# A change to a kernel

A Trainium2 kernel in raw Bass. Each change is traced through the code before it is run; then its result is given, and at the end why.

## The inputs

From the reference program:

~~~python
kernel_name = 'mk_prb_d1_jaxref_r4_78d7f6'
_drawn_inputs = setup_inputs
def setup_inputs(seed: int=0):
    np.random.seed(seed)
    _w = jnp.asarray
    def _L0_attn_setup():
        import jax, jax.numpy as jnp
        import numpy as np
        D_MODEL = 256
        D_STATE = 16
        D_CONV = 4
        EXPAND = 2
        D_INNER = D_MODEL * EXPAND
        B_SZ = 2
        SEQ = 1024
        key = jax.random.key(seed)
        ks = jax.random.split(key, 11)
        rn = lambda i, shape, scale=1.0: jax.random.normal(ks[i], shape, jnp.float32) * scale
        return {'x': rn(0, (B_SZ, SEQ, D_MODEL)), 'W_in': rn(1, (D_MODEL, D_INNER), D_MODEL ** (-0.5)), 'b_in': rn(2, (D_INNER,), 0.01), 'conv_w': rn(3, (D_INNER, 1, D_CONV), 0.1), 'conv_b': rn(4, (D_INNER,), 0.01), 'A': rn(5, (D_STATE, D_STATE), 0.1), 'Bp': rn(6, (D_STATE,)), 'Cp': rn(7, (D_STATE,)), 'Dp': rn(8, (1,)), 'W_out': rn(9, (D_INNER, D_MODEL), D_INNER ** (-0.5)), 'b_out': rn(10, (D_MODEL,), 0.01)}
    _L0_attn_in = _L0_attn_setup()
    def _L0_ffn_setup():
        import jax, jax.numpy as jnp
        import numpy as np
        NUM_HEADS = 16
        TOP_K = 2
        key = jax.random.key(seed)
        ks = jax.random.split(key, 5)
        B, S, D, E = (4, 512, 256, 8)
        scale = 0.02
        return {'x': jax.random.normal(ks[0], (B, S, D), dtype=jnp.float32), 'W_qkv': jax.random.normal(ks[1], (D, 3 * D), dtype=jnp.float32) * scale, 'b_qkv': jnp.zeros((3 * D,), dtype=jnp.float32), 'W_gate': jax.random.normal(ks[2], (D, E), dtype=jnp.float32) * scale, 'b_gate': jnp.zeros((E,), dtype=jnp.float32), 'W_experts': jax.random.normal(ks[3], (E, D, D), dtype=jnp.float32) * scale, 'b_experts': jnp.zeros((E, D), dtype=jnp.float32)}
    _L0_ffn_in = _L0_ffn_setup()
    _d = {'L0_attn_x': _L0_attn_in['x'], 'L0_attn_W_in': _L0_attn_in['W_in'], 'L0_attn_b_in': _L0_attn_in['b_in'], 'L0_attn_conv_w': _L0_attn_in['conv_w'], 'L0_attn_conv_b': _L0_attn_in['conv_b'], 'L0_attn_A': _L0_attn_in['A'], 'L0_attn_Bp': _L0_attn_in['Bp'], 'L0_attn_Cp': _L0_attn_in['Cp'], 'L0_attn_Dp': _L0_attn_in['Dp'], 'L0_attn_W_out': _L0_attn_in['W_out'], 'L0_attn_b_out': _L0_attn_in['b_out'], 'L0_ffn_W_qkv': _L0_ffn_in['W_qkv'], 'L0_ffn_b_qkv': _L0_ffn_in['b_qkv'], 'L0_ffn_W_gate': _L0_ffn_in['W_gate'], 'L0_ffn_b_gate': _L0_ffn_in['b_gate'], 'L0_ffn_W_experts': _L0_ffn_in['W_experts'], 'L0_ffn_b_experts': _L0_ffn_in['b_experts']}
    _x0 = _d['L0_attn_x']
    _d['L0_attn_x'] = jax.random.normal(jax.random.fold_in(jax.random.key(seed), 1), (8, 512, 256), dtype=_x0.dtype)
    del _x0
    return _d
def setup_inputs(seed=0):
    import zlib
    import numpy as np
    out = dict(_drawn_inputs(seed))
    spreads = {'L0_ffn_b_qkv': (0.0, 0.1),
     'L0_ffn_b_gate': (0.0, 0.273),
     'L0_ffn_b_experts': (0.0, 0.361)}
    factors = {'L0_attn_b_in': 8.0, 'L0_attn_b_out': 6.082, 'L0_ffn_W_qkv': 4.433}
    for name, (base, spread) in spreads.items():
        noise = np.random.default_rng([zlib.crc32(name.encode()), seed]).standard_normal(out[name].shape)
        drawn = base * np.exp(spread * noise) if base else spread * noise
        out[name] = jnp.asarray(drawn.astype(out[name].dtype))
    for name, factor in factors.items():
        out[name] = (out[name] * factor).astype(out[name].dtype)
    return out
~~~

## The kernel

This version passes the check below. Parts that the changes do not touch are left out, as marked.

~~~python
from collections import namedtuple
from contextlib import ExitStack
import concourse.bass as bass
from concourse import mybir
F32 = mybir.dt.float32
F32R = mybir.dt.float32r
ALU = mybir.AluOpType
ACT = mybir.ActivationFunctionType
AX = mybir.AxisListType
NB = 8
NG = 4 * NB
# ... lines 12 to 36 stand in the diff
    todo = [(k, b, i) for b in range(NB) for k, i in WANTED if b == 0 or k not in "GB"]
    todo = sorted((u for u in todo if u not in at), key=lambda u: 32 * u[1] + WANTED[u[0], u[2]])
    def after(key, k):
# ... lines 40 to 68 stand in the diff
            spent -= COST["X"]
        g, rest = divmod(t - LAG - 9, 8)
        if rest == 0 and 0 <= g < NG:
            row.append(("P", g // 4, g))
            spent -= COST["P"]
        while spent > 0:
            k = next((k for k, u in enumerate(todo) if soonest(*u) <= t), None)
            if k is None:
                break
            u = todo.pop(k)
            for u in [u, ("Z", u[1], 1)] if u[0] == "Z" else [u]:
                row.append(u)
                at[u] = t
                spent -= COST[u[0]]
            if u[0] == "Z":
                todo.remove(u)
            if u[0] == "Y" and u[2] == 3:
                xh[u[1] + 1] = max(ln[u[1] + 1] + 5, t + 1)
                ln[u[1] + 2] = max(32 * u[1] + 64 - 29, xh[u[1] + 1] + 1)
    assert not todo, todo
    for b in range(NB):
        assert max(at["Q", b, 0], at["Q", b, 1]) < 32 * b - 5 + 5 * (b == 0)
        assert max(at["Q", b, 2], at["Q", b, 3]) < 32 * b + 11
        assert b == 0 or at["C", b - 1, 0] < at["V", b, 3] + 6
        assert b < 2 or at["M", b - 2, 15] < at["V", b, 3] + 6
        assert b == 0 or xh[b - 1] + 3 < ln[b] + 5 and at["T", b - 1, 1] < ln[b] + 3
    units, n, item, uses, frees, held = {}, 0, 0, [0] * 3, [0] * 3, [None] * 3
    used, free = [-9] * 3, [-9] * 3
    for t, row in steps.items():
        units[t] = []
        for k, (kind, b, i) in enumerate(row):
            bank = min((j for j in range(3) if free[j] <= t), key=lambda j: used[j])
            n += 1
            used[bank] = n
# ... lines 103 to 111 stand in the diff
            item += 2 * (kind in "MO")
            held[bank] = u
            units[t].append(u)
# ... lines 115 to 121 stand in the diff
        ("c", "POOL", 5), ("h0", "POOL", 5), ("h1", "POOL", 5), ("l", "DVE", 6)]
ON = {name: on for name, on, _ in GATE}
def gate_at(t, engine):
    for b in range(NB):
        for name, on, late in GATE:
            if on == engine and UNIT["V", b, 3].t + 1 + late == t:
                yield b, name
def early(t):
# ... lines 130 to 135 stand in the diff
def y_read(t):
    return [(u.b, u.i) for u in early(t) + late(t) if u.kind == "Y"]
def program(nc, x, wqk, bqk, wvg, bv, bg, win, bin_, cw, cwt, cb, A, AT_, Bp, Cp, Dp, wout, bout, wexp, bexp, out, kd, rd):
    ctx = ExitStack()
    with ctx:
        def sb(name, shape, dt=F32):
            return ctx.enter_context(nc.sbuf_tensor(name, shape, dt))
# ... lines 143 to 146 left out
        PS = [ctx.enter_context(nc.psum_tensor(f"PS{i}", [128, 512], F32)) for i in range(4)]
        OB, FB = PS[0], PS[1:4]
        SB = ctx.enter_context(nc.psum_tensor("SB", [128, 2, 512], F32))
        TB = ctx.enter_context(nc.psum_tensor("TB", [128, 2, 512], F32))
# ... lines 151 to 156 stand in the diff
            tiny = start.enter_context(nc.sbuf_tensor("tiny", [128, 4, 512], F32))
            halves = start.enter_context(nc.sbuf_tensor("halves", [128, 2, 256], F32R))
        xTh1 = sb("xTh1", [128, 2, 512], F32R)
        xTl1 = sb("xTl1", [128, 2, 512], F32R)
# ... lines 161 to 172 left out
        wouth = sb("wouth", [128, 4, 256], F32R)
        woutl = sb("woutl", [128, 4, 256], F32R)
# ... lines 175 to 178 left out
        Bt = sb("Bt", [128, 4, 512])
        V = sb("V", [128, 2, 4, 16, 17])
        acc = sb("acc", [128, 3, 4, 256])
        xn = sb("xn", [128, 4, 256])
        xh = sb("xh", [128, 1024], F32R)
        xl = sb("xl", [128, 1024], F32R)
        ys = sb("ys", [128, 2, 512])
        th = sb("th", [128, 512])
        ot = sb("ot", [128, 512])
        ident = sb("ident", [128, 128])
# ... lines 189 to 203 left out
        at = sb("at", [128, 256])
        mt = sb("mt", [128, NM, 256])
        bq = sb("bq", [128, 4])
        cwc = sb("cwc", [128, 4, 4])
        G = sb("G", [128, 6, 4, 8])
# ... lines 209 to 221 left out
        kp = ys[0:1, :, :].rearrange("p a c -> p (a c)")[:, 0:768]
        Rraw = ys[:, :, :].rearrange("p a c -> p (a c)")[:, 0:640]
        onesf = ot[:, 0:1]
        xhn = xh[:, :].rearrange("p (a c) -> p a c", a=4)
        xln = xl[:, :].rearrange("p (a c) -> p a c", a=4)
        zh = xh[:, :].rearrange("p (a c) -> p a c", a=2)
        zl = xl[:, :].rearrange("p (a c) -> p a c", a=2)
        s_w = [sem(f"w_in{i}") for i in range(8)]
        s_c = [sem(f"const_in{i}") for i in range(8)]
# ... lines 231 to 238 left out
        s_out = sem("stored")
        s_S, s_ST, s_PV = sem("S_done"), sem("ST_done"), sem("PV_done")
        s_full = [sem(f"bank_full{i}") for i in range(3)]
        s_kx, s_kr = sem("krylov_mm"), sem("response_mm")
        s_free = [sem(f"bank_free{i}") for i in range(3)]
        s_hi = [sem(f"w_hi{i}") for i in range(8)]
        s_ex, s_mh, s_ot = sem("exp_done"), sem("max_hi"), sem("ot_copied")
        s_xTh, s_V, s_qkh, s_zh = sem("xT_hi"), sem("V_copied"), sem("qk_hi"), sem("z_hi")
        s_th, s_yh, s_xh, s_mc = sem("tanh_done"), sem("y_hi"), sem("x_hi"), sem("mt_filled")
        s_pm0, s_Rh, s_bh = sem("decay_done"), sem("R_hi"), sem("b_hi")
        s_lo = [sem(f"w_lo{i}") for i in range(8)]
        s_init = sem("vector_init")
        s_mx = sem("max_done")
        s_bn, s_ag, s_ve, s_xn = sem("bn_done"), sem("aggr_done"), sem("var_done"), sem("xn_done")
        s_cv, s_y, s_rc = sem("conv_taps"), sem("y_done"), sem("recip_done")
        s_kv, s_kp, s_Rl = sem("krylov_copied"), sem("kernel_row"), sem("R_lo")
        s_bw, s_bl = sem("bias_products"), sem("b_lo")
        s_id, s_pc, s_pad, s_rs = sem("identity"), sem("pool_consts"), sem("pads"), sem("rstd_done")
        s_hp, s_wr = sem("half_power"), sem("ranks")
        s_xl, s_yl, s_mt, s_ad = sem("x_lo"), sem("y_lo"), sem("mt_added"), sem("att_added")
        s_gate = {"DVE": sem("gate_vector"), "POOL": sem("gate_pool"), "ACT": sem("gate_scalar")}
        def kp_rows(w):
            return w.rearrange("(k p) n -> p k n", p=128)
        stages = [
            (Pt[:, 0, :, :], wqk, wqkh[:, :, :], wqkl[:, :, :], 1.0),
            (Pt[:, 1, :, :].rearrange("p a c -> p (a c)")[:, 0:528].rearrange("p (k n) -> p k n", k=2), wvg,
             wvh[:, :, :], wvl[:, :, :], 1.0),
# ... lines 266 to 272 stand in the diff
        small = [
            (am[:, 0, :], A), (am[:, 1, :], AT_), (V0[:, 0:1], Bp.rearrange("(p o) -> p o", o=1)),
            (cpc[:, :], Cp.rearrange("(p o) -> p o", o=1)), (dpc[:, :], Dp.rearrange("(p o) -> p o", o=1)),
            (bq[:, :], bqk), (bgb[:, :], bg), (cwc[:, :, :], cw),
        ]
        C_A, C_AT, C_BP, C_CP, C_DP, C_BQ, C_BG, C_CW = range(8)
        def full(kind, b, i):
            u = UNIT[kind, b, i]
            return s_full[u.bank], u.use
        def freed(kind, b, i):
            u = UNIT[kind, b, i]
            return s_free[u.bank], u.frees
        def bank_read(u):
            return (s_mc, u.item + 2) if u.kind in "MO" else (s_free[u.bank], u.frees)
# ... lines 287 to 294 left out
        def half_stack(e, g, h, s):
            r, p = g % 3, 64 * (g % 2) + 32 * h
            b, half = g // 4, g % 4 // 2
            for i in (0, 1):
                e.wait_ge(*freed("Q", b, 2 * half + i))
# ... lines 300 to 310 left out
        def _(e):
            def three(P, pairs, start=True, stop=True):
                n, k, ins = 3 * len(pairs), 0, None
                for (lh, ll), (rh, rl) in pairs:
# ... lines 315 to 318 left out
            def unit(u):
                P, b, i = FB[u.bank], u.b, u.i
                if u.before is not None:
                    e.wait_ge(*bank_read(u.before))
                if u.kind == "X":
                    e.wait_ge(s_mx, 8 * i + 8)
                    if i == 0:
                        e.wait_ge(s_init, 5)
                    ins = e.transpose(P[0:72, 0:128], mx[:, i % 2, :, :].rearrange("p h c -> p (h c)"), ident[:, :])
                elif u.kind == "P":
                    e.wait_ge(s_ot, i + 1)
                    for a in range(4):
                        ins = e.transpose(P[:, 128 * a:128 * a + 128], ot[:, 128 * a:128 * a + 128], ident[:, :])
                elif u.kind == "T":
                    if b == 0:
                        e.wait_ge(s_id, 2)
                    for a in range(4):
                        if i == 0:
                            e.wait_ge(s_xn, 4 * b + a + 1)
                        ins = e.transpose(P[:, 128 * a:128 * a + 128], xn[:, a, 128 * i:128 * i + 128], ident[:, :])
                elif u.kind == "V":
                    if i == 0:
                        e.wait_ge(*freed("T", b, 1))
                        if b == 0:
                            e.wait_ge(s_lo[W_VG], 1)
# ... lines 344 to 346 left out
                elif u.kind == "Q":
                    half, w = divmod(i, 2)
                    if i == 0:
                        e.wait_ge(*freed("T", b, 1))
                        if b == 0:
                            e.wait_ge(s_lo[W_QK], 1)
# ... lines 353 to 355 left out
                elif u.kind == "Z":
                    if i == 0:
                        e.wait_ge(s_xl, 4 * b + 4)
                        if b == 0:
                            e.wait_ge(s_Rl, 1)
# ... lines 361 to 366 left out
                elif u.kind == "Y":
                    if i == 0:
                        e.wait_ge(*freed("Z", b, 1))
                        if b == 0:
                            e.wait_ge(s_lo[W_IN], 1)
# ... lines 372 to 374 left out
                elif u.kind == "C":
                    e.wait_ge(*gate_done(b, "l"))
                    for a in range(4):
                        ins = e.transpose(P[0:72, 128 * a:128 * a + 128], F(cst[:, a, :]), ident[:, :])
                elif u.kind == "M":
                    a, e2 = i % 4, i // 4
                    if b == 0 and a == 0:
                        e.wait_ge(s_lo[W_E[e2]], 1)
# ... lines 383 to 385 left out
                elif u.kind == "O":
                    half, a2 = divmod(i, 2)
                    if a2 == 0:
                        e.wait_ge(s_yl, 4 * b + 2 * half + 2)
                        if half == 0:
                            e.wait_ge(*freed("C", b, 0))
                            if b == 0:
                                e.wait_ge(s_be, 48)
                                e.wait_ge(s_lo[W_OUT], 4)
                    for a in (2 * a2, 2 * a2 + 1):
# ... lines 396 to 399 left out
                        ins = three(o, [((yh[:, 2 * half + k, ts], yl[:, 2 * half + k, ts]),
                                         (wouth[:, 2 * half + k, :], woutl[:, 2 * half + k, :])) for k in range(2)],
                                    start=(half == 1))
                elif u.kind == "G":
# ... lines 404 to 407 left out
                elif u.kind == "B":
# ... lines 409 to 412 left out
                ins.then_inc(s_full[u.bank], 1)
            def krylov(s):
# ... lines 415 to 417 left out
                if s == 0:
                    e.wait_ge(s_pm0, 2)
                    e.wait_ge(s_c[C_BP], 16)
# ... lines 421 to 453 left out
            def values(m):
                g, a = m // 4, m % 4
                e.wait_ge(s_ex, 2 * m + 2)
                if a == 0:
                    if g:
                        e.wait_ge(s_ot, g)
                    else:
                        e.wait_ge(s_init, 1)
                        e.wait_ge(s_pc, 1)
                    if g % 4 == 0:
                        e.wait_ge(s_V, 4 * (g // 4) + 4)
                for j in range(4):
# ... lines 466 to 473 stand in the diff
                if LAG <= t < STEPS + LAG:
                    turned(t - LAG)
                m, odd = divmod(t - LAG - 2, 2)
                if odd == 0 and 0 <= m < STEPS // 2:
                    values(m)
                for u in AT[t]:
                    unit(u)
# ... lines 481 to 490 stand in the diff
                stg, src, hi, lo, sc = stages[w]
                e.wait_ge(s_w[w], 16)
                e.activation(hi, stg, ACT.Copy, scale=sc).then_inc(s_hi[w], 1)
            def mt_copy(item, P, scale=None):
                if item >= NM:
                    e.wait_ge(s_mt, item - NM + 1)
                if scale is None:
                    return e.copy(mt[:, item % NM, :], P)
# ... lines 499 to 505 stand in the diff
                    if i:
                        e.wait_ge(*max_rows(i - 1))
                    e.copy(mh[:, :], P[0:16, 0:128]).then_inc(s_mh, 1)
                elif u.kind == "T":
                    if b == 1:
                        e.wait_ge(s_lo[W_E2 if i == 0 else W_E3], 1)
                    e.copy(xTh[b % 2][:, i, :], P[:, :]).then_inc(s_xTh, 1)
                elif u.kind == "V":
                    if b >= 2 and i == 0:
                        e.wait_ge(s_PV, 16 * (b - 1))
                    e.copy(V[:, b % 2, i, :, 0:16], P[:, 0:256].rearrange("p (h d) -> p h d", h=16)).then_inc(s_V, 1)
                elif u.kind == "Q":
                    half, w = divmod(i, 2)
                    g = 4 * b + 2 * half
                    if w == 0:
# ... lines 521 to 524 left out
                        else:
                            e.wait_ge(s_c[C_BQ], 16)
                    m = 2 * w + half
                    e.activation(qkh[:, w, :], P[:, :], ACT.Identity, bias=bq[:, m:m + 1]).then_inc(s_qkh, 1)
                elif u.kind == "Z":
# ... lines 530 to 535 stand in the diff
                    e.copy(cT[:, :], P[0:72, :]).then_inc(s_free[u.bank], 1)
                elif u.kind == "M":
                    a, e2 = i % 4, i // 4
# ... lines 539 to 543 left out
                elif u.kind == "O":
                    for k in range(2):
                        mt_copy(u.item + k, P[:, 256 * k:256 * k + 256]).then_inc(s_mc, 1)
                elif u.kind == "B":
                    if i == 0:
                        e.wait_ge(s_lo[W_E0], 1)
                        e.wait_ge(s_lo[W_E1], 1)
# ... lines 551 to 557 stand in the diff
                    e.wait_ge(*full("B", 0, 3))
                e.activation(th[:, :], ys[:, d % 2, :], ACT.Tanh, scale=0.5).then_inc(s_th, 1)
            def y_hi(b, d):
                e.wait_ge(s_y, 4 * b + d + 1)
                if b:
                    e.wait_ge(*full("O", b - 1, d // 2 * 2 + 1))
                elif d == 0:
                    e.wait_ge(*full("B", 0, 3))
                e.copy(yh[:, d, :], th[:, :]).then_inc(s_yh, 1)
            def x_hi(b, a):
                e.wait_ge(s_xn, 4 * b + a + 1)
                if b and a == 0:
                    e.wait_ge(*full("Y", b - 1, 3))
                e.copy(xhn[:, a, :], xn[:, a, :]).then_inc(s_xh, 1)
            def krylov(s):
# ... lines 573 to 575 left out
                if s < 8:
                    e.copy(Pm[:, (s + 1) % 2, :], P[0:16, 256:288]).then_inc(s_kv, 1)
                e.copy(V0[:, m:2 * m], P[0:16, 0:m]).then_inc(s_kv, 1)
            def at_start(t):
                if t == 0:
                    split(W_E0)
# ... lines 582 to 599 stand in the diff
            e.dma_start(stages[W_QK][0], kp_rows(wqk)).then_inc(s_w[W_QK], 16)
            for i in (C_CP, C_DP):
                e.dma_start(*small[i]).then_inc(s_c[i], 16)
            e.dma_start(stages[W_VG][0], kp_rows(wvg)).then_inc(s_w[W_VG], 16)
            e.wait_ge(s_c[C_A], 16)
            e.wait_ge(s_c[C_AT], 16)
# ... lines 606 to 609 left out
            split(W_QK)
            for t in range(-1, END + 1):
                for u in early(t):
                    unit(u)
                T = t - LAG
                if 0 <= T < STEPS:
# ... lines 616 to 623 stand in the diff
                g, rest = divmod(t - LAG - 8, 8)
                if rest == 0 and 0 <= g < NG:
                    e.wait_ge(s_PV, 4 * g + 4)
                    if g:
                        e.wait_ge(*full("P", (g - 1) // 4, g - 1))
                    else:
                        e.wait_ge(*full("G", 0, 0))
                        e.wait_ge(s_kr, 1)
                    e.copy(ot[:, :], OB[:, :]).then_inc(s_ot, 1)
                for u in late(t):
                    unit(u)
                    if t == -1:
                        if (u.kind, u.i) == ("T", 1):
# ... lines 637 to 643 stand in the diff
                            e.wait_ge(s_kp, 1)
# ... lines 645 to 653 stand in the diff
                        x_hi(b, t - XH[b])
                for b, name in gate_at(t, "ACT"):
                    e.wait_ge(*gate_done(b, "s"))
                    e.activation(G[:, 1, :, :], G[:, 0, :, :], ACT.Exp).then_inc(s_gate["ACT"], 1)
                at_start(t)
        @block.vector
        def _(e):
            def split(w):
                stg, src, hi, lo, sc = stages[w]
                e.wait_ge(s_hi[w], 1)
                if w == W_OUT:
                    for a in range(4):
                        e.scalar_tensor_tensor(out=lo[:, a, :], in0=stg[:, a, :], scalar=sc, in1=F(hi)[:, a, :],
# ... lines 667 to 695 stand in the diff
                    e.wait_ge(s_mh, i + 1)
                    ins = e.tensor_tensor(ml[:, :], P[0:16, 0:128], F(mh[:, :]), ALU.subtract)
                elif u.kind == "P":
                    return normalise(i)
                elif u.kind == "T":
                    e.wait_ge(s_xTh, 2 * b + i + 1)
                    ins = e.tensor_tensor(xTl[b % 2][:, i, :], P[:, :], F(xTh[b % 2][:, i, :]), ALU.subtract)
                elif u.kind == "V":
                    e.wait_ge(s_V, 4 * b + i + 1)
                    if i == 0:
                        if b:
                            e.wait_ge(*gate_done(b - 1, "c"))
                        else:
                            e.wait_ge(s_c[C_BG], 16)
                    ins = e.tensor_tensor(G[:, 0, i, :], P[:, 256:264], bgb[:, :], ALU.add)
                elif u.kind == "Q":
                    half, w = divmod(i, 2)
                    m = 2 * w + half
                    e.wait_ge(s_qkh, 4 * b + i + 1)
                    ins = e.scalar_tensor_tensor(out=qkl[:, w, :], in0=P[:, :], scalar=bq[:, m:m + 1],
                                                 in1=F(qkh[:, w, :]), op0=ALU.add, op1=ALU.subtract)
                elif u.kind == "Z" and i == 1:
                    for f in range(2):
                        v = UNIT["Z", b, f]
                        e.wait_ge(s_zh, 2 * b + f + 1)
# ... lines 721 to 728 stand in the diff
                    ins = e.tensor_copy(srow[:, 3:515], P[0:1, :])
                else:
                    return
                ins.then_inc(s_free[u.bank], 1)
            def normalise(g):
                u = UNIT["P", g // 4, g]
                O4 = FB[u.bank][:, :].rearrange("p (a c) -> p a c", c=32)
                e.wait_ge(s_full[u.bank], u.use)
                if g:
                    e.wait_ge(*freed("P", (g - 1) // 4, g - 1))
# ... lines 739 to 742 left out
                e.tensor_tensor(at[:, :].rearrange("p (a c) -> p a c", c=16), O4[:, :, 0:16],
                                rc[:, :].unsqueeze(2).to_broadcast([128, 16, 16]),
                                ALU.mult).then_inc(s_free[u.bank], 1)
            def gate(b, name):
                def bc(v):
                    return v.unsqueeze(2).to_broadcast([128, 4, 8])
                def after(*names):
                    for k in names:
                        e.wait_ge(*gate_done(b, k))
                src = 2 if name in ("x0", "q0") else 0
                if name == "m":
                    for a in range(4):
                        e.wait_ge(*freed("V", b, a))
                    ins = e.tensor_reduce(g4[:, 0, :], G[:, 0, :, :], AX.X, ALU.max)
                elif name == "z":
                    after("e")
                    ins = e.tensor_reduce(g4[:, 1, :], G[:, 1, :, :], AX.X, ALU.add)
                elif name == "r":
                    after("z")
                    ins = e.reciprocal(g4[:, 2, :], g4[:, 1, :])
                elif name[0] == "x":
                    after(*(("g",) if name == "x0" else ("d", "q0")))
                    ins = e.tensor_reduce(g4[:, 3, :], G[:, src, :, :], AX.X, ALU.max)
                elif name[0] == "q":
                    after("x" + name[1])
                    ins = e.tensor_tensor(G[:, 3, :, :], G[:, src, :, :], bc(g4[:, 3, :]), ALU.is_ge)
                elif name[0] == "y":
                    after("w" + name[1])
                    ins = e.tensor_reduce(g4[:, 4, :], G[:, 3, :, :], AX.X, ALU.max)
                elif name[0] == "k":
                    after("y" + name[1])
                    ins = e.tensor_tensor(G[:, 4 + int(name[1]), :, :], G[:, 3, :, :], bc(g4[:, 4, :]), ALU.is_equal)
                elif name == "d":
                    after("k0")
                    ins = e.scalar_tensor_tensor(out=G[:, 0, :, :], in0=G[:, 4, :, :], scalar=-2.0, in1=G[:, 2, :, :],
                                                 op0=ALU.mult, op1=ALU.add)
                else:
                    after("h0", "h1")
                    if b == 0:
                        e.wait_ge(s_init, 4)
                    ins = e.tensor_tensor(cst[:, :, 20:28], cpad[:, b % 2, :, :], F(cst[:, :, 0:8]), ALU.subtract)
                ins.then_inc(s_gate["DVE"], 1)
            def layer_norm(b, k):
# ... lines 786 to 794 left out
                if k == 3:
                    e.wait_ge(s_ag, 4 * b + 4)
                    e.tensor_scalar(ve[:, :], mv[:, :, 1], 1e-5, None, ALU.add).then_inc(s_ve, 1)
                if 5 <= k < 9:
                    a = k - 5
                    if a == 0:
                        e.wait_ge(s_rs, b + 1)
                        if b:
                            e.wait_ge(s_xl, 4 * b)
                            e.wait_ge(*full("T", b - 1, 1))
                    e.tensor_scalar(xn[:, a, :], acc[:, b % 3, a, :], mv[:, a, 0:1], rs[:, a:a + 1], ALU.subtract,
                                    ALU.mult).then_inc(s_xn, 1)
            def at_start(t):
                if t == 0:
                    split(W_E0)
                elif t == 1:
                    e.wait_ge(s_bt, 48)
                    e.tensor_tensor(bwr[0:4, :], bwr[0:4, :], binr, ALU.mult).then_inc(s_bw, 1)
                elif t == 2:
                    e.wait_ge(s_Rh, 1)
                    e.tensor_tensor(Rl[:, :], Rraw, F(Rh[:, :]), ALU.subtract).then_inc(s_Rl, 1)
                elif t == 4:
                    split(W_IN)
# ... lines 818 to 824 stand in the diff
                e.wait_ge(s_S, t + 1)
                if t % 8 == 0 and g >= 2:
                    e.wait_ge(*full("X", (g - 2) // 4, g - 2))
                e.tensor_reduce(mx[:, g % 2, 0:2, 4 * jj + a], SB[:, :, :], AX.X, ALU.max).then_inc(s_mx, 1)
            e.memset(OB[:, :], 0.0).then_inc(s_init, 1)
            e.memset(F(cst[:, :, :]), 0.0).then_inc(s_init, 1)
            e.memset(F(be[:, :]), 0.0).then_inc(s_init, 1)
            e.wait_ge(s_init, 2)
            e.memset(F(cst[:, :, 0:28]), 1.0).then_inc(s_init, 1)
            e.memset(mx[:, :, :, :], 0.0).then_inc(s_init, 1)
            e.memset(srow[:, 0:3], 0.0).then_inc(s_init, 1)
            for k in range(9):
                layer_norm(0, k)
            split(W_QK)
# ... lines 839 to 853 stand in the diff
                for b, name in gate_at(t, "DVE"):
                    gate(b, name)
                for b in range(1, NB):
# ... lines 857 to 864 left out
        def _(e):
            last = {}
            def acc_settled(b, a):
                if (b, a) in last:
                    e.wait_ge(*last[b, a])
                else:
                    e.wait_ge(s_xn, 4 * b + a + 1)
            def grow(item, b, a):
# ... lines 873 to 875 left out
                e.tensor_tensor(v, v, mt[:, item % NM, :], ALU.add).then_inc(s_mt, 1)
                last[b, a] = s_mt, item + 1
            def add_attention(g):
                b, c = g // 4, 64 * (g % 4)
                v = acc[:, b % 3, :, c:c + 64]
                e.wait_ge(*freed("P", b, g))
                for a in range(4):
                    acc_settled(b, a)
                e.tensor_tensor(v, v, at[:, :].rearrange("p (a c) -> p a c", a=4), ALU.add).then_inc(s_ad, 1)
                for a in range(4):
                    last[b, a] = s_ad, g + 1
            def gate(b, name):
# ... lines 888 to 891 left out
                if name == "s":
                    e.wait_ge(*gate_done(b, "m"))
                    ins = e.tensor_tensor(G[:, 0, :, :], G[:, 0, :, :], bc(g4[:, 0, :]), ALU.subtract)
                elif name == "g":
                    e.wait_ge(*gate_done(b, "r"))
                    ins = e.tensor_tensor(G[:, 2, :, :], G[:, 1, :, :], bc(g4[:, 2, :]), ALU.mult)
                elif name[0] == "w":
# ... lines 899 to 901 left out
                    ins = e.tensor_tensor(G[:, 3, :, :], G[:, 3, :, :], wrb, ALU.mult)
                elif name == "t":
                    e.wait_ge(*gate_done(b, "k1"))
                    ins = e.tensor_tensor(G[:, 1, :, :], G[:, 4, :, :], G[:, 5, :, :], ALU.add)
                elif name == "c":
                    e.wait_ge(*gate_done(b, "t"))
                    if b >= 2:
                        e.wait_ge(s_mc, UNIT["M", b - 2, 15].item + 2)
                    if b:
                        e.wait_ge(*full("C", b - 1, 0))
                    ins = e.tensor_tensor(cpad[:, b % 2, :, :], G[:, 2, :, :], G[:, 1, :, :], ALU.mult)
                else:
                    if b == 0:
                        e.wait_ge(s_init, 4)
# ... lines 916 to 918 left out
            def split(w):
                stg, src, hi, lo, sc = stages[w]
                e.wait_ge(s_hi[w], 1)
                e.tensor_tensor(lo, stg, F(hi), ALU.subtract).then_inc(s_lo[w], 1)
            def unit(u):
                if u.kind in "MO":
                    for k in range(2):
                        grow(u.item + k, u.b, u.i % 4 if u.kind == "M" else 2 * (u.i % 2) + k)
# ... lines 927 to 929 left out
            e.memset(ident[:, :], 0.0).then_inc(s_id, 1)
            e.wait_ge(s_id, 1)
            e.affine_select(out=ident[:, :], in_=ident[:, :], compare_op=ALU.not_equal, fill=1.0, base=0,
                            pattern=[[-1, 128]], channel_multiplier=1).then_inc(s_id, 1)
            e.wait_ge(s_id, 2)
            e.memset(kp, 0.0).then_inc(s_id, 1)
            e.wait_ge(s_id, 3)
# ... lines 937 to 949 left out
            e.memset(V[:, :, :, :, 16:17], 1.0).then_inc(s_pc, 1)
# ... lines 951 to 959 left out
            for t in range(-1, END + 1):
# ... lines 961 to 964 left out
                for b in range(1, NB):
# ... lines 966 to 969 left out
                for b in range(NB):
                    a = t - XH[b]
# ... lines 972 to 980 stand in the diff
                        e.wait_ge(s_be, 48)
                    e.tensor_tensor(yl[:, d, :], th[:, :], F(yh[:, d, :]), ALU.subtract).then_inc(s_yl, 1)
        @block.sync
        def _(e):
            def load_const(c):
                e.dma_start(*small[c]).then_inc(s_c[c], 16)
            def load_w(w):
                e.dma_start(stages[w][0], kp_rows(stages[w][1])).then_inc(s_w[w], 16)
            def load_x(b):
                e.dma_start(acc[:, b % 3, :, :], x[b].rearrange("(a p) d -> p a d", p=128)).then_inc(s_x[b % 3], 16)
# ... lines 991 to 993 left out
            def max_row(g):
                e.wait_ge(*freed("X", g // 4, g))
# ... lines 996 to 999 left out
            def store(b):
                e.wait_ge(s_ad, 4 * b + 4)
                e.wait_ge(s_mt, max(UNIT["O", b, 3].item, UNIT["M", b, 15].item) + 2)
                e.dma_start(out[b].rearrange("(a p) d -> p a d", p=128), acc[:, b % 3, :, :]).then_inc(s_out, 16)
            for a in range(4):
                e.dma_start(acc[:, 0, a, :], x[0, 128 * a:128 * a + 128, :]).then_inc(s_x0[a], 16)
            for i in (C_BQ, C_BG, C_CW):
                load_const(i)
            load_w(W_E0)
            load_w(W_E1)
            e.dma_start(bwr[0:4, :], cwt).then_inc(s_bt, 16)
            e.dma_start(bwr[4:5, :], cb).then_inc(s_bt, 16)
# ... lines 1012 to 1022 stand in the diff
                if rest == 0 and 2 <= g < NG:
                    stack(g)
                if t == 3:
                    e.wait_ge(*freed("G", 0, 0))
# ... lines 1027 to 1029 left out
                if t == 10:
                    e.wait_ge(s_bl, 1)
                    e.wait_ge(s_init, 3)
                    for part, src in ((slice(0, 10), bhi), (slice(10, 20), blo), (slice(20, 28), bhi[0:8, :])):
                        e.dma_start(F(be[part, :]), F(src)).then_inc(s_be, 16)
# ... lines 1035 to 1046 stand in the diff
    import concourse.bacc as _bacc
    from concourse import mybir as _mybir
    from concourse.bass_utils import run_bass_kernel_spmd as _run
# ... lines 1050 to 1054 left out
    lay = {
        "x": t["L0_attn_x"],
        "wqk": heads(wqkv[:, 0:512]),
        "bqk": heads(bqkv[0:512]).reshape(4, 128).T,
# ... lines 1059 to 1064 left out
        "cwt": t["L0_attn_conv_w"].T,
        "cb": t["L0_attn_conv_b"].reshape(1, 512),
        "A": t["L0_attn_A"],
        "AT": t["L0_attn_A"].T,
# ... lines 1069 to 1071 left out
        "wout": t["L0_attn_W_out"],
# ... lines 1073 to 1088 left out
~~~

## The check

Each version is built for the chip and then run in the instruction-level simulator with its race detector on. The run must end, and the outputs must be finite and agree with the reference within bounds. A version can fail by a data race, a semaphore race, a deadlock, NaN or inf, wrong values, a read of memory that it has not written, or a refusal by the build. The simulator fills memory that was never written with NaN and refuses most reads of bytes that still belong to an earlier tile. The race detector takes semaphore waits and drains, with what follows from them, as order. Queue order serves between TensorE's matmuls and transposes, except in the row-tile case below; on another engine it does not order a compute instruction's write after an earlier compute instruction's read, whatever the distance. It also counts as data races, when nothing orders them, two engines on one PSUM bank and 32-partition quadrant, reads included; two matmuls from different row tiles of one tiling mode into one bank and quadrant; and two Pool instructions in which different Q7 cores both read or both write the same 16 partitions, the cores being counted from each operand's start partition. A wait on an engine's compute instruction covers its earlier compute instructions. Most reads of SBUF or PSUM bytes last written under another tensor's name are refused, padding included.

## Change 1, to the kernel above

~~~diff
--- before.py
+++ after.py
@@ -12,25 +12,24 @@
 STEPS = 8 * NG
 LAG = 11
 END = STEPS + LAG + 5
-NP = 4
+NP = 3
 NM = 4
-STEP_US = 3.1
 W_QK, W_VG, W_E0, W_E1, W_IN, W_OUT, W_E2, W_E3 = range(8)
 W_E = (W_E0, W_E1, W_E2, W_E3)
 Unit = namedtuple("Unit", "kind b i t read bank use frees item before")
 COST = {"T": 0.45, "V": 0.75, "Q": 1.42, "Z": 2.05, "Y": 1.42, "C": 0.45, "M": 1.42, "O": 1.5, "G": 2.8, "B": 0.55,
         "X": 0.15, "P": 0.45}
-WANTED = {("T", i): -20 for i in range(2)}
-WANTED.update({("V", i): -17 for i in range(4)})
-WANTED.update({("Z", i): -14 for i in range(2)})
-WANTED.update({("Q", i): -12 if i < 2 else 4 for i in range(4)})
+WANTED = {("T", i): -30 for i in range(2)}
+WANTED.update({("V", i): -30 for i in range(4)})
+WANTED.update({("Z", i): -20 for i in range(2)})
+WANTED.update({("Q", i): -30 for i in range(4)})
 WANTED.update({("Y", i): 4 * i - 8 for i in range(4)})
-WANTED.update({("M", i): 2 * i - 7 for i in range(16)})
-WANTED.update({("O", i): i // 2 * 8 + 4 + i % 2 * 2 for i in range(4)})
-WANTED.update({("C", 0): -8, ("G", 0): -10, ("B", 0): -10, ("B", 1): -10, ("B", 2): -10, ("B", 3): -10})
+WANTED.update({("M", i): 2 * i for i in range(16)})
+WANTED.update({("O", i): i // 2 * 8 + 6 + i % 2 * 2 for i in range(4)})
+WANTED.update({("C", 0): -12, ("G", 0): -10, ("B", 0): -10, ("B", 1): -10, ("B", 2): -10, ("B", 3): -10})
 def plan():
     steps = {t: [] for t in range(-2, END + 1)}
-    at, xh, ln = {}, {0: 0}, {0: -1, 1: 4}
+    at, xh, ln = {}, {0: -1}, {0: -1, 1: 2}
     steps[-1] = [(k, 0, i) for k, i in (("T", 0), ("T", 1), ("Q", 0), ("Q", 1), ("V", 0), ("V", 1), ("V", 2), ("V", 3))]
     for u in steps[-1]:
         at[u] = -1
@@ -40,29 +39,31 @@
         return at[key] + k if key in at else END
     def soonest(kind, b, i):
         if kind == "T":
-            return max([ln.get(b, END) + 5] + [after(("M", b - 2, n), 1) for n in range(16) if b >= 2])
+            return max([ln.get(b, END) + 5, 7] + [after(("M", b - 2, n), 1) for n in range(16) if b >= 2])
         if kind == "V":
-            return max(after(("T", b, 1), 1), 32 * b - 18)
+            return max(after(("T", b, 1), 1), 32 * b - 18 if b > 1 else 0)
         if kind == "Q":
-            return max(after(("T", b, 1), 1), 32 * b - 10 if i < 2 else 32 * b + 6 if b else 2)
+            return max(after(("T", b, 1), 1), 32 * b - 10 if i < 2 else 32 * b + 6 if b else 1)
         if kind == "G":
             return 2
         if kind == "B":
             return after(("G", 0, 0), 3)
         if kind == "Z":
-            return max(xh[b] + 3, 5) if b in xh else END
+            return max(xh[b] + 3, 4) if b in xh else END
         if kind == "Y":
             t = after(("Z", b, 1), 1) if i == 0 else after(("Y", b, i - 1), 4)
             return max(t, after(("B", 0, 3), 1)) if b == 0 else t
         if kind in "CM":
             return after(("V", b, 3), 8 if kind == "M" else 9)
-        return max(after(("Y", b, i // 2 * 2 + 1), 7), after(("C", b, 0), 1))
-    spent = 0.0
+        return max(after(("Y", b, i // 2 * 2 + 1), 9), after(("C", b, 0), 1))
+    def fixed(t):
+        pairs = (0 <= t < STEPS) + (LAG <= t < STEPS + LAG)
+        return 0.45 * pairs + 1.05 * (LAG + 2 <= t < STEPS + LAG + 2 and (t - LAG) % 2 == 0)
+    last, spent = STEPS + LAG - 3, 0.0
     for t in range(END):
         row = steps[t]
-        spent = min(spent, 0.0) + (STEP_US if t >= 32 else 3.7) - (0.9 if t < LAG else 0.5 if t >= STEPS else 0.95)
-        if t > LAG and (t - LAG) % 2 == 0 and t < STEPS + LAG + 2:
-            spent -= 1.05
+        left = sum(COST[u[0]] for u in todo) + sum(fixed(n) + (COST["X"] + COST["P"]) / 8 for n in range(t, last))
+        spent = min(spent, 0.0) + left / max(last - t, 1) - fixed(t)
         g, rest = divmod(t - 8, 8)
         if rest == 0 and 0 <= g < NG:
             row.append(("X", g // 4, g))
@@ -103,9 +104,7 @@
             uses[bank] += 1
             frees[bank] += kind not in "MO"
             u = Unit(kind, b, i, t, t + (k == len(row) - 1), bank, uses[bank], frees[bank], item, held[bank])
-            if kind == "Y":
-                free[bank] = u.read + 1
-            elif kind == "Z":
+            if kind == "Z":
                 free[bank] = END if i == 0 else t
                 if i == 1:
                     free[units[t][-1].bank] = t
@@ -115,7 +114,7 @@
     return units, xh, ln
 AT, XH, LN = plan()
 UNIT = {(u.kind, u.b, u.i): u for units in AT.values() for u in units}
-KRYLOV = {("T", 1): (6,), ("Q", 0): (7,), ("Q", 1): (8,)}
+KRYLOV = {("T", 1): (6, 7), ("Q", 0): (8,)}
 GATE = [("m", "DVE", 0), ("s", "POOL", 0), ("e", "ACT", 1), ("z", "DVE", 2), ("r", "DVE", 2), ("g", "POOL", 2),
         ("x0", "DVE", 3), ("q0", "DVE", 3), ("w0", "POOL", 3), ("y0", "DVE", 4), ("k0", "DVE", 4), ("d", "DVE", 4),
         ("x1", "DVE", 4), ("q1", "DVE", 4), ("w1", "POOL", 4), ("y1", "DVE", 5), ("k1", "DVE", 5), ("t", "POOL", 5),
@@ -130,6 +129,8 @@
     return AT[t - 1][-1:] if t - 1 in AT else []
 def late(t):
     return AT[t][:-1] if t in AT else []
+def store_at(b):
+    return max(UNIT["P", b, 4 * b + 3].read + 1, UNIT["M", b, 15].read + 2, UNIT["O", b, 3].read + 2)
 def gate_count(b, name):
     mine = [n for n, on, _ in GATE if on == ON[name]]
     return b * len(mine) + mine.index(name) + 1
@@ -151,6 +152,7 @@
         qst = sb("qst", [128, 3, 2, 512], F32R)
         kst = sb("kst", [128, 3, 2, 512], F32R)
         Pt = sb("Pt", [128, NP, 2, 512])
+        uc = sb("uc", [128, 2, 512])
         with ExitStack() as start:
             raw2 = start.enter_context(nc.sbuf_tensor("raw2", [128, 2, 512], F32))
             raw3 = start.enter_context(nc.sbuf_tensor("raw3", [128, 2, 512], F32))
@@ -266,7 +268,7 @@
             (Bt[:, 0:2, :], wexp[:, 0:512], weh[:, :, 0:512], wel[:, :, 0:512], 1.0),
             (Bt[:, 2:4, :], wexp[:, 512:1024], weh[:, :, 512:1024], wel[:, :, 512:1024], 1.0),
             (Pt[:, 2, :, :], win, winh[:, :, :], winl[:, :, :], 1.0),
-            (Pt[:, 3, :, :].rearrange("p a c -> p (a c)").rearrange("p (k n) -> p k n", k=4), wout, wouth[:, :, :], woutl[:, :, :], 0.5),
+            (uc[:, :, :].rearrange("p a c -> p (a c)").rearrange("p (k n) -> p k n", k=4), wout, wouth[:, :, :], woutl[:, :, :], 0.5),
             (raw2[:, :, :], wexp[:, 1024:1536], weh[:, :, 1024:1536], wel[:, :, 1024:1536], 1.0),
             (raw3[:, :, :], wexp[:, 1536:2048], weh[:, :, 1536:2048], wel[:, :, 1536:2048], 1.0),
         ]
@@ -466,8 +468,15 @@
                     ins = e.matmul(OB[32 * j:32 * j + 17, :], V[:, g // 4 % 2, a, 4 * (g % 4) + j, :],
                                    Pt[:, (2 * m + j % 2) % NP, j // 2, :], start=(a == 0), stop=(a == 3))
                 ins.then_inc(s_PV, 1)
+            def idle_turns(n):
+                for _ in range(n):
+                    e.matmul(OB[:, 0:128], ident[:, :], ident[:, :], start=True, stop=True)
+            e.wait_ge(s_id, 2)
+            e.wait_ge(s_init, 1)
+            idle_turns(5)
             for s in range(6):
                 krylov(s)
+                idle_turns(1)
             for t in range(-1, END):
                 if 0 <= t < STEPS:
                     score(t)
@@ -481,10 +490,12 @@
                     if t == -1:
                         for s in KRYLOV.get((u.kind, u.i), ()):
                             krylov(s)
-                        if (u.kind, u.i) == ("V", 0):
+                        if (u.kind, u.i) == ("Q", 1):
                             e.wait_ge(s_kv, 17)
                             e.wait_ge(s_c[C_CP], 16)
                             e.matmul(TB[0:1, 1, :], cpc[:, :], V0[:, :], start=True, stop=True).then_inc(s_kr, 1)
+                if t == -1:
+                    idle_turns(10)
         @block.scalar
         def _(e):
             def split(w):
@@ -499,7 +510,7 @@
                 return e.activation(mt[:, item % NM, :], P, ACT.Copy, scale=scale)
             def unit(u):
                 P, b, i = FB[u.bank], u.b, u.i
-                if u.kind in "PYG" or u.kind == "Z" and i == 0:
+                if u.kind in "PG" or u.kind == "Z" and i == 0:
                     return
                 e.wait_ge(s_full[u.bank], u.use)
                 if u.kind == "X":
@@ -530,6 +541,13 @@
                     e.wait_ge(*full("Z", b, 0))
                     for f in range(2):
                         e.copy(zh[:, f, :], FB[UNIT["Z", b, f].bank][:, :]).then_inc(s_zh, 1)
+                elif u.kind == "Y":
+                    n = 4 * b + i
+                    if n >= 2:
+                        e.wait_ge(s_cv, 4 * n - 4)
+                    else:
+                        e.wait_ge(s_lo[W_OUT], 4)
+                    e.copy(uc[:, i % 2, :], P[:, :]).then_inc(s_free[u.bank], 1)
                 elif u.kind == "C":
                     if b:
                         e.wait_ge(*full("O", b - 1, 1))
@@ -551,7 +569,7 @@
                     e.copy(Bt[:, i, :], P[:, :]).then_inc(s_free[u.bank], 1)
             def tanh(b, d):
                 n = 4 * b + d
-                e.wait_ge(*freed("Y", b, d))
+                e.wait_ge(s_cv, 4 * n + 4)
                 if n:
                     e.wait_ge(s_yl, n)
                 else:
@@ -582,18 +600,18 @@
                 elif t == 2:
                     e.wait_ge(s_rr, 16)
                     e.copy(Rh[:, :], Rraw).then_inc(s_Rh, 1)
-                elif t == 3:
+                elif t == 1:
                     split(W_E1)
                 elif t == 4:
                     split(W_IN)
+                elif t == 3:
+                    split(W_E2)
                 elif t == 5:
-                    split(W_E2)
-                elif t == 7:
                     split(W_E3)
                 elif t == 8:
                     e.wait_ge(s_br, 48)
                     e.copy(bhi, braw).then_inc(s_bh, 1)
-                elif t == 9:
+                elif t == 6:
                     split(W_OUT)
             for i in (C_A, C_AT, C_BP):
                 e.dma_start(*small[i]).then_inc(s_c[i], 16)
@@ -616,8 +634,6 @@
                     e.wait_ge(s_ST, T + 1)
                     if T >= NP:
                         e.wait_ge(s_PV, (T - NP) // 2 + 1)
-                    elif T == 3:
-                        e.wait_ge(s_lo[W_OUT], 4)
                     else:
                         e.wait_ge(s_lo[(W_QK, W_VG, W_IN)[T]], 1)
                     e.activation(Pt[:, T % NP, :, :], TB[:, :, :], ACT.Exp, scale=0.25).then_inc(s_ex, 1)
@@ -637,7 +653,7 @@
                             split(W_VG)
                         for s in KRYLOV.get((u.kind, u.i), ()):
                             krylov(s)
-                        if (u.kind, u.i) == ("V", 0):
+                        if (u.kind, u.i) == ("Q", 1):
                             e.wait_ge(s_kr, 1)
                             e.wait_ge(s_id, 3)
                             e.copy(kp[:, 256:768], TB[0:1, 1, :]).then_inc(s_kp, 1)
@@ -645,9 +661,9 @@
                             e.wait_ge(s_c[C_DP], 16)
                             e.activation(kp[:, 256:257], kp[:, 256:257], ACT.Identity,
                                          bias=dpc[:, :]).then_inc(s_kp, 1)
+                for b, d in y_read(t - 6):
+                    y_hi(b, d)
                 for b, d in y_read(t - 4):
-                    y_hi(b, d)
-                for b, d in y_read(t - 2):
                     tanh(b, d)
                 for b in range(NB):
                     if 0 <= t - XH[b] < 4:
@@ -667,29 +683,26 @@
                                                op0=ALU.mult, op1=ALU.subtract).then_inc(s_lo[w], 1)
                 else:
                     e.tensor_tensor(lo, stg, F(hi), ALU.subtract).then_inc(s_lo[w], 1)
-            def conv(b, d, taps):
-                u = UNIT["Y", b, d]
-                P, y, n = FB[u.bank], ys[:, d % 2, :], 4 * b + d
-                for s in taps:
-                    if s == 0:
-                        e.wait_ge(s_full[u.bank], u.use)
-                        if n >= 2:
-                            e.wait_ge(s_y, n - 1)
-                        else:
-                            e.wait_ge(*full("G", 0, 0))
-                            e.wait_ge(s_Rl, 1)
-                            e.wait_ge(*freed("B", 0, d))
-                            if n == 0:
-                                e.wait_ge(s_c[C_CW], 16)
-                        if b == 0 and d >= 2:
-                            e.wait_ge(*freed("B", 0, d))
-                        ins = e.scalar_tensor_tensor(out=y, in0=P[:, :], scalar=cwc[:, d, 3:4], in1=Bt[:, d, :],
-                                                     op0=ALU.mult, op1=ALU.add)
+            def conv(b, d, s):
+                y, v, n = ys[:, d % 2, :], uc[:, d % 2, :], 4 * b + d
+                if s == 0:
+                    e.wait_ge(*freed("Y", b, d))
+                    if n >= 2:
+                        e.wait_ge(s_y, n - 1)
                     else:
-                        e.wait_ge(s_cv, 3 * n + s)
-                        ins = e.scalar_tensor_tensor(out=y[:, s:512], in0=P[:, 0:512 - s], scalar=cwc[:, d, 3 - s:4 - s],
-                                                     in1=y[:, s:512], op0=ALU.mult, op1=ALU.add)
-                    ins.then_inc(s_free[u.bank] if s == 3 else s_cv, 1)
+                        e.wait_ge(*full("G", 0, 0))
+                        e.wait_ge(s_Rl, 1)
+                        if n == 0:
+                            e.wait_ge(s_c[C_CW], 16)
+                    if b == 0:
+                        e.wait_ge(*freed("B", 0, d))
+                    ins = e.scalar_tensor_tensor(out=y, in0=v, scalar=cwc[:, d, 3:4], in1=Bt[:, d, :],
+                                                 op0=ALU.mult, op1=ALU.add)
+                else:
+                    e.wait_ge(s_cv, 4 * n + s)
+                    ins = e.scalar_tensor_tensor(out=y[:, s:512], in0=v[:, 0:512 - s], scalar=cwc[:, d, 3 - s:4 - s],
+                                                 in1=y[:, s:512], op0=ALU.mult, op1=ALU.add)
+                ins.then_inc(s_cv, 1)
             def unit(u):
                 P, b, i = FB[u.bank], u.b, u.i
                 if u.kind == "X":
@@ -721,8 +734,6 @@
                         e.tensor_tensor(zl[:, f, :], FB[v.bank][:, :], F(zh[:, f, :]),
                                         ALU.subtract).then_inc(s_free[v.bank], 1)
                     return
-                elif u.kind == "Y":
-                    return conv(b, i, (0, 1))
                 elif u.kind == "G":
                     e.wait_ge(s_full[u.bank], u.use)
                     e.wait_ge(s_init, 6)
@@ -818,7 +829,7 @@
                 elif t == 8:
                     e.wait_ge(s_bh, 1)
                     e.tensor_tensor(blo, braw, F(bhi), ALU.subtract).then_inc(s_bl, 1)
-                elif t == 9:
+                elif t == 6:
                     split(W_OUT)
             def largest(t):
                 g, a, jj = t // 8, t % 8 // 2, t % 2
@@ -839,15 +850,16 @@
             for t in range(-1, END + 1):
                 if 0 <= t < STEPS:
                     largest(t)
-                for b, d in y_read(t - 1):
-                    conv(b, d, (2, 3))
+                for s in range(4):
+                    for b, d in y_read(t - s - 1):
+                        conv(b, d, s)
                 for u in early(t):
                     unit(u)
                 for u in late(t):
                     unit(u)
                     if t == -1 and (u.kind, u.i) == ("T", 1):
                         split(W_VG)
-                for b, d in y_read(t - 3):
+                for b, d in y_read(t - 5):
                     e.wait_ge(s_th, 4 * b + d + 1)
                     e.scalar_tensor_tensor(out=th[:, :], in0=th[:, :], scalar=1.0, in1=ys[:, d % 2, :], op0=ALU.add,
                                            op1=ALU.mult).then_inc(s_y, 1)
@@ -972,9 +984,9 @@
                     if 0 <= a < 4:
                         e.wait_ge(s_xh, 4 * b + a + 1)
                         e.tensor_tensor(xln[:, a, :], xn[:, a, :], F(xhn[:, a, :]), ALU.subtract).then_inc(s_xl, 1)
-                if t in (3, 5, 7):
-                    split(W_E[t // 2])
-                for b, d in y_read(t - 4):
+                if t in (1, 3, 5):
+                    split(W_E[t // 2 + 1])
+                for b, d in y_read(t - 6):
                     e.wait_ge(s_yh, 4 * b + d + 1)
                     if b == 0 and d < 2:
                         e.wait_ge(*full("B", 0, 3))
@@ -1012,11 +1024,12 @@
             e.dma_start(binr, bin_).then_inc(s_bt, 16)
             for part, src in ((slice(32, 40), bexp), (slice(40, 41), bout), (slice(41, 42), bv)):
                 e.dma_start(tiny[part, 2, 0:256], src).then_inc(s_br, 16)
+            for w in (W_IN, W_E2, W_OUT):
+                load_w(w)
             half_stack(e, 0, 0, s_st[0])
             stack(1)
-            for w in (W_IN, W_E2, W_E3, W_OUT):
-                load_w(w)
             load_x(1)
+            load_w(W_E3)
             load_x(2)
             for t in range(0, END + 2):
                 g, rest = divmod(t + 5, 8)
@@ -1035,12 +1048,12 @@
                 g, rest = divmod(t - 8, 8)
                 if rest == 0 and 0 <= g < NG:
                     max_row(g)
-                b, rest = divmod(t - LAG - 35, 32)
-                if rest == 0 and 0 <= b < NB:
-                    store(b)
-                    if b + 3 < NB:
-                        e.wait_ge(s_out, 16 * b + 16)
-                        load_x(b + 3)
+                for b in range(NB):
+                    if t == store_at(b):
+                        store(b)
+                        if b + 3 < NB:
+                            e.wait_ge(s_out, 16 * b + 16)
+                            load_x(b + 3)
             e.wait_ge(s_out, 16 * NB)
 def kernel(**inputs):
     import numpy as _np
~~~

### Trace

**1. Hunks in order.**
- Plan constants: `NP` 4→3, `STEP_US` removed, new `WANTED` keys, `xh[0]=-1`, `ln[1]=2`.
- `soonest` and the budget: `fixed`, `left`, `last=264`.
- Y bank release loses its `read+1` special case.
- `KRYLOV` becomes (6,7) after T1 and 8 after Q0. `store_at` is new.
- `uc` [128,2,512] F32 becomes the W_OUT stage in place of `Pt[:,3]`.
- PE: `idle_turns` on `OB[:,0:128]`; the response matmul moves to after Q1.
- ACT: copies Y from PSUM to `uc`; splits are re-timed; the T==3 wait goes; `y_hi` is at read+6 and `tanh` at read+4.
- DVE: `conv` reads `uc` one tap per step, and every tap increments `s_cv`. The y product is at read+5, the W_OUT split at 6.
- Pool: splits at 1, 3, 5; `yl` at read+6.
- Sync: weight load order and store steps.

**2. Space and names.** `Pt` shrinks by 2·512·4 = 4096 B and `uc` adds 4096 B, both ahead of the `start` stack. The sum and the overlay addresses behind it stay put. W_OUT's view of `uc` is 1024 floats as 4×256, the same shape as before.

**3. Pt with three slots.** Exp T writes slot T%3 and waits `s_PV >= (T-3)//2+1`.
- T=3 replaces T=0, read by values(0): value 1. T=4 replaces T=1: value 1. T=5 replaces T=2, read by values(1): value 2. T=255 replaces T=252, read by values(126): 252//2+1 = 127.
- PE order: values(0) is at t=13 and needs `s_ex` 2, and exps 0 and 1 need no PV. values(1), at t=15, needs exp 3, which needs only values(0). No cycle.
- T=0,1,2 wait for the low splits of QK, VG and IN, the stages in slots 0, 1 and 2.

**4. Idle turns.** Does the identity product disturb OB? `e.wait_ge(s_init, 1)` covers DVE's memset and `s_id` 2 covers the identity. The output is 128 fp32 columns of one bank. Later values use `start=(a == 0)`, so live rows are overwritten. Rows 32j+17..31 keep finite 0/1 values; after the transpose these are columns 17..31 of each group. `normalise` multiplies `O4[:, :, 0:16]`; the lines for `rc` are left out. ACT first reads OB after `s_PV` 4, behind every idle turn on PE.

**5. Krylov order.** PE: T0, T1, krylov 6, 7, Q0, 8, Q1, response. ACT follows the same unit order. Eight double copies plus one give `s_kv`=17, which the response awaits. The PSUM operand lines are left out. ACT waits `s_kr` after Q1 and PE issues it after Q1, so the orders match.

**6. Plan, first trips.** todo costs 386.5. Fixed work plus X/P shares is 381.15. So 767.65/264 = 2.908 per step.
- t=1: Q2, Q3. t=2: G. t=4: both Z. t=5: B0, B1. t=6: B2, B3. t=7: Y0, M0. t=8: X, C, M1, T(1,0). t=11: Y1, V2. t=15: Y2 alone. t=19: Y3 alone.

Does ACT meet Y0's `e.wait_ge(s_lo[W_OUT], 4)` before its own split? Y0 is in `late(7)`, and ACT's `at_start(6)` comes before it. DVE's split at step 6 supplies four increments. The bound `after(("B",0,3),1)` gives 7, so no deadlock there.

**7. Other splits.** Pool at 1, 3, 5 computes `W_E[t // 2 + 1]` = E1, E2, E3, and ACT issues their high halves at 1, 3, 5. B0 at 5 needs E0 and E1. T(1,0) at 8 needs E2, T(1,1) at 9 needs E3. All are earlier. W_IN is split at 4 and needed at 7.

**8. uc and ys reuse.** Copy n waits `s_cv >= 4n-4`, which is 4(n-2)+4: all four taps of n-2. Tap 0 waits for the copy's `s_free`, and `s_y >= n-1` frees the ys slot after the product, which itself waited for tanh. Taps 1..3 wait 4n+s, so each in-place read follows the previous write. For b=0, `freed("B",0,d)` covers all four d. ACT is now the only reader of a Y bank and increments its free semaphore. `th` is held by `s_yl >= n`.

**9. Suspicion: can taps of two Y units interleave?** `y_read` uses read steps while `soonest` spaces placement by 4. If Yi is last in its row (read at+1) and Yi+1 comes exactly 4 later but not last, reads are 3 apart. Then the loop `for s in range(4)` would issue tap 0 of n+1 before tap 3 of n. That would lift `s_cv` to 4n+4 too soon, and tanh(n) could race tap 3.

Traced reads:
- b=0: 7, 11, 16, 20.
- b=1: placed at 32, 36, 40, 44, each last, reads 33, 37, 41, 45.

Past the ramp, an odd step has about 0.97 net budget, less than one Y, so a Y there is last. An even step has about 2.02, less X or P. An approximate run of b=2 gives places 66, 72, 76, 80 with reads 67, 72, 76, 81. For b=3: 101, 106, 110, 114 with reads 102, 106, 110, 115. No gap of 3 so far. Batches 4..7 depend on margins of a few hundredths and remain open; no printed assertion excludes a gap of 3.

**10. Y pipeline.** At read r: ACT copy r, taps r+1..r+4, tanh r+4, product r+5, `y_hi` and `yl` r+6. Tap 3 precedes DVE's units in step r+4. O is at least 9 after the odd Y, past `yl` at no more than at+7. No cross-engine cycle appears.

**11. Assertions and stores.** b=1: Q1 at 23 < 27, Q3 at 38 < 43. b=2: 57 < 59. b=3: 86 < 91, 102 < 107. The `xh` test for b=2 is 23 < 40. `store_at` follows P, M and O reads, while `s_ad` and `s_mt` still guard the DMA. The last P is at 268, so its term is at most 270, inside `range(0, END + 2)`, which ends at 273. x(3) is loaded after store 0 near step 46, and `ln[3]` is 67.

**12. Weighing.** The riskiest new access is DVE's read of `uc` and ACT's reuse of it, closed by `freed("Y", b, d)` and `s_cv >= 4n-4` as long as tap order holds. The one open danger is a read gap of 3 in batches 4..7, which would surface as a data race. Traced batches avoid it, and the other changed waits close. The forecast is a pass, with that reservation.

Verdict before the run: it passes the check (chance of passing: 68 in 100).

### Result

The version failed with a data race.

~~~text
RaceCondition: Single-core race (core 0)
WRITE(xTl1) without proper synchronization with prior op READ(raw3) which is Pool instruction #51, but this WRITE is only synchronized with Pool instructions through #50.
Prior Instruction I-9549 :  PL TensorTensor wait:S[w_hi7]>=1 out=[dt.float32r@wel_set+1536:[[4096, 128], [2048, 2], [1, 512]]] in=[dt.float32@raw3_set:[[1024, 128], [1, 1024]], dt.float32@weh_set+1536:[[4096, 128], [2048, 2], [1, 512]]] op=AluOpType.subtract  update:S[w_lo7]++1
Current Instruction I-7771 : DVE TensorTensor wait:S[xT_hi]>=3 out=[dt.float32r@xTl1_set:[[1024, 128], [1, 512]]] in=[dt.float32@PS2_set:[[512, 128], [1, 512]], dt.float32@xTh1_set:[[1024, 128], [1, 512]]] op=AluOpType.subtract  update:S[bank_free1]++1
~~~

## Trying a fix

Pool #51 is the `W_E3` split, which reads `raw3` and increments `w_lo7`. The writer is DVE's T(1,0) subtraction into `xTl1`, which waits for `s_xTh` 3. After `start` closes, `xTh1` takes the bytes of `raw2` and `xTl1` those of `raw3`, 4096 bytes each. ACT's T(1,0) copy awaits only `W_E2`, enough for `xTh1`; the `W_E3` wait stands at i == 1. DVE is ordered through #50, likely gate h1, awaited by gate l. The change's `ln[1]=2` with `max(ln.get(b, END) + 5, 7)` lets T(1,0) come as early as step 8, where nothing else supplies that order. A repair must put `W_E3` before both T(1,0) writes. ACT's copy is the best place, since `s_xTh` carries it to DVE; Pool splits E2 before E3, so one wait covers both.

~~~diff
--- before.py
+++ after.py
@@ -520,5 +520,5 @@
                 elif u.kind == "T":
                     if b == 1:
-                        e.wait_ge(s_lo[W_E2 if i == 0 else W_E3], 1)
+                        e.wait_ge(s_lo[W_E3], 1)
                     e.copy(xTh[b % 2][:, i, :], P[:, :]).then_inc(s_xTh, 1)
                 elif u.kind == "V":
~~~

ACT's copy now follows Pool's `W_E3` split, and DVE's write follows that copy, so `raw3` has been read before `xTl1` replaces it. Space and counts stay. ACT and Pool issue this split at step 5, before T(1,0) at 8, so no cycle should form; T(1,1) already needed that semaphore. The remaining risk is a second fault hidden behind this one, above all a read gap of 3 between Y units in later batches, left open by step 9. Chance of passing: 71 in 100.

The patched version passed the check.

The passing run confirms the missing order; the patched version was not run on a chip. It cures the fault. That a repair "must put `W_E3` before both T(1,0) writes" is too strict: ACT's copy into `xTh1` needs only W_E2 for its own bytes, and a wait for W_E3 in DVE's T branch would order just the write that needs it. "as early as step 8" is false: the bound is 7, and the trace places it at 8. That #50 is h1 stays a guess.

## Why change 1 failed

A compute instruction's write into reused bytes needs a path of semaphore waits or drains from every earlier reader; the Trainium skill's overview calls unsynchronised access by independent engines a real hazard. A late split could compute `wel` from overwritten weights on a chip. Before, T(1) had key 12, so M0..M9 came first and `mt_copy`'s wait on `s_mt` likely protected the write. With key 2 only M0 and M1 precede it, and that wait begins at item 4.

The trace in hindsight. Step 7 went wrong: "T(1,0) at 8 needs E2, T(1,1) at 9 needs E3. All are earlier." T(1,0) needs E3 too, because DVE's part of that unit writes `xTl1` over `raw3`. The step took plan step numbers as order between engines. ACT's place after its own W_E3 high split does not show that Pool's low split has finished.

Step 2 noted that the overlays behind `Pt` stay put, then never matched old buffers to new ones. Listing the reader of each half and the first writer of the new name would have shown a guard that came only at T(1,1). The `WANTED` and `soonest` hunks would have shown the M units from M2 on no longer ahead of T(1); the bound from `ln[1]=2` alone does not explain the lost order.

Step 12's "The one open danger is a read gap of 3 in batches 4..7" is therefore false. Its "the other changed waits close" looks only at changed waits, while the wait that no longer sufficed was an unchanged one. The patched version has the same plan and conv order, and the check found no race there. Step 9 itself proves nothing for batches 4..7.

To carry over. When a schedule change moves a first write into reused memory, an old access to those bytes, or the work that ordered the two, match old and new buffers byte for byte and find a path of semaphore waits or drains from every old reader and writer to that write. Step numbers shared by two engines order nothing.
